# A change to a kernel

A Trainium2 kernel in raw Bass. Each change is traced through the code before it is run; then its result is given, and at the end why.

## The inputs

From the reference program:

~~~python
kernel_name = 'mk_macaron_d1_jaxref_r8_72aaf0'
_drawn_inputs = setup_inputs
def setup_inputs(seed: int=0):
    np.random.seed(seed)
    _w = jnp.asarray
    def _L0_attn_setup():
        import jax, jax.numpy as jnp
        import numpy as np
        N_HEADS = 16
        ROPE_BASE = 10000.0
        def _rope(x):
            B, L, H, Dh = x.shape
            half = Dh // 2
            inv_freq = 1.0 / ROPE_BASE ** (jnp.arange(0, half, dtype=jnp.float32) / half)
            ang = jnp.arange(L, dtype=jnp.float32)[:, None] * inv_freq[None, :]
            cos = jnp.concatenate([jnp.cos(ang), jnp.cos(ang)], axis=-1).astype(x.dtype)
            sin = jnp.concatenate([jnp.sin(ang), jnp.sin(ang)], axis=-1).astype(x.dtype)
            cos = cos[None, :, None, :]
            sin = sin[None, :, None, :]
            x1, x2 = (x[..., :half], x[..., half:])
            rot = jnp.concatenate([-x2, x1], axis=-1)
            return x * cos + rot * sin
        key = jax.random.key(seed)
        k1, k2, k3 = jax.random.split(key, 3)
        B, L, D = (2, 256, 128)
        x = jax.random.normal(k1, (B, L, D), dtype=jnp.float32)
        w_qkv = jax.random.normal(k2, (3 * D, D), dtype=jnp.float32) * D ** (-0.5)
        w_out = jax.random.normal(k3, (D, D), dtype=jnp.float32) * D ** (-0.5)
        return {'x': x, 'w_qkv': w_qkv, 'w_out': w_out}
    _L0_attn_in = _L0_attn_setup()
    def _L0_ffn_setup():
        import jax, jax.numpy as jnp
        import numpy as np
        B, S, D, E, F = (2, 256, 128, 14, 256)
        key = jax.random.key(seed)
        k = jax.random.split(key, 4)
        h = jax.random.normal(k[0], (B, S, D), dtype=jnp.float32)
        router_w = jax.random.normal(k[1], (D, E), dtype=jnp.float32) * 0.02
        w1 = jax.random.uniform(k[2], (E, D, F), dtype=jnp.float32, minval=-1.0, maxval=1.0) * float(np.sqrt(6.0 / D))
        w2 = jax.random.uniform(k[3], (E, F, D), dtype=jnp.float32, minval=-1.0, maxval=1.0) * float(np.sqrt(6.0 / F))
        b1 = jnp.zeros((E, F), dtype=jnp.float32)
        b2 = jnp.zeros((E, D), dtype=jnp.float32)
        return {'h': h, 'router_w': router_w, 'w1': w1, 'b1': b1, 'w2': w2, 'b2': b2}
    _L0_ffn_in = _L0_ffn_setup()
    _d = {'L0_attn_x': _L0_attn_in['x'], 'L0_attn_w_qkv': _L0_attn_in['w_qkv'], 'L0_attn_w_out': _L0_attn_in['w_out'], 'L0_ffn_router_w': _L0_ffn_in['router_w'], 'L0_ffn_w1': _L0_ffn_in['w1'], 'L0_ffn_b1': _L0_ffn_in['b1'], 'L0_ffn_w2': _L0_ffn_in['w2'], 'L0_ffn_b2': _L0_ffn_in['b2']}
    _x0 = _d['L0_attn_x']
    _d['L0_attn_x'] = jax.random.normal(jax.random.fold_in(jax.random.key(seed), 1), (4, 1024, 128), dtype=_x0.dtype)
    del _x0
    return _d
def setup_inputs(seed=0):
    import zlib
    import numpy as np
    out = dict(_drawn_inputs(seed))
    spreads = {'L0_ffn_b1': (0.0, 0.711), 'L0_ffn_b2': (0.0, 0.684)}
    factors = {}
    for name, (base, spread) in spreads.items():
        noise = np.random.default_rng([zlib.crc32(name.encode()), seed]).standard_normal(out[name].shape)
        drawn = base * np.exp(spread * noise) if base else spread * noise
        out[name] = jnp.asarray(drawn.astype(out[name].dtype))
    for name, factor in factors.items():
        out[name] = (out[name] * factor).astype(out[name].dtype)
    return out
~~~

## The kernel

This version passes the check below. Parts that the changes do not touch are left out, as marked.

~~~python
import concourse.bass as bass
from concourse import mybir
from contextlib import ExitStack
FP32 = mybir.dt.float32
BF16 = mybir.dt.bfloat16
ALU = mybir.AluOpType
ACT = mybir.ActivationFunctionType
AX = mybir.AxisListType
P = 128
B, L, D = 4, 1024, 128
H, DH = 16, 8
LT = L // P
HALF = 512
NC = L // HALF
GH = 4
NG = H // GH
EPS = 1e-5
SCALE = float(DH) ** -0.5
STACK = 9 * DH
SHIFT = 96
KROWS = SHIFT + 3
SLOTS = 4
E, F = 14, 256
FC = F // P
TILES = B * LT
HT = TILES // 2
RING = 6
HR = -(-(HT + E - 1) // RING)
ROUNDS = 2 * HR
BLOCKS = ROUNDS * RING
HB = BLOCKS // 2
W1, B1 = 0, F
W2 = B1 + FC
B2 = W2 + FC * D
WX = B2 + D
assert ROUNDS % 2 == 0 and 2 * RING % 4 == 0
STORES = 12 * 16
SHARED = 2 * GH * L + B * LT * D + 3 * L
class Memory:
    def __init__(self, nc, ctx):
        self.nc, self.ctx = nc, ctx
    def sb(self, name, shape, dt=FP32):
        return self.ctx.enter_context(self.nc.sbuf_tensor(name, shape, dt))
    def ps(self, name, shape, dt=FP32):
        return self.ctx.enter_context(self.nc.psum_tensor(name, shape, dt))
    def sem(self, name):
        return self.ctx.enter_context(self.nc.semaphore(name))
def over_batches(eng, batch):
    batch(0)
    with eng.Fori(1, B) as b:
        batch(b)
def wait_past(eng, sem, value):
    if not isinstance(value, int) or value > 0:
        eng.wait_ge(sem, value)
# ... lines 55 to 61 left out
        def _(sp):
            sp.dma_start(m.x[:, 0, :, :], x[0, :, :].rearrange("(i p) d -> p i d", p=P)).then_inc(m.x_loaded[0], 16)
            sp.dma_start(m.router[:, :], router).then_inc(m.router_loaded, 16)
            sp.dma_start(m.b1_rows[:, :], b1.rearrange("e (c p) -> (e c) p", p=P)).then_inc(m.bias_loaded, 16)
            sp.dma_start(m.consts[:, :], consts).then_inc(m.consts_loaded, 16)
            for b in range(1, B):
                sp.dma_start(m.x[:, b, :, :], x[b, :, :].rearrange("(i p) d -> p i d", p=P)).then_inc(m.x_loaded[b], 16)
            sp.wait_ge(zeros_set, 1)
            for h in range(2):
                sp.dma_start(m.slots_in[h].rearrange("n p d -> p n d"), m.zeros[:, :].unsqueeze(1).to_broadcast([P, HB, D]))\
                    .then_inc(m.slots_cleared, 16)
        @block.gpsimd
        def _(pool):
            pool.memset(m.ident[:, :], 0.0).then_inc(id_step, 1)
            pool.memset(m.minus_half[:, :], -0.5).then_inc(set_step, 1)
            pool.memset(m.ones_bf[:, :], 1.0).then_inc(set_step, 1)
            pool.wait_ge(id_step, 1)
            pool.affine_select(out=m.ident[:, :], in_=m.ident[:, :], compare_op=ALU.not_equal, fill=1.0,
                               base=0, pattern=[[-1, P]], channel_multiplier=1).then_inc(id_step, 1)
            pool.wait_ge(set_step, 2)
            pool.affine_select(out=m.upper[:, :], in_=m.ones_bf[:, :], compare_op=ALU.is_ge, fill=0.0,
                               base=0, pattern=[[1, P]], channel_multiplier=-1).then_inc(set_step, 1)
            pool.wait_ge(id_step, 2)
            pool.wait_ge(set_step, 3)
        @block.vector
        def _(dve):
            dve.memset(m.zeros[:, :], 0.0).then_inc(zeros_set, 1)
            dve.memset(m.ones[:, :], 1.0).then_inc(ones_set, 1)
            dve.wait_ge(ones_set, 1)
# ... lines 91 to 103 left out
def chunk_stats(dve, m, b, c):
    for i in range(4 * c, 4 * c + 4):
        dve.bn_stats(m.stats[:, b * LT + i, :], m.x[:, b, i, :]).then_inc(m.stats_done, 1)
def layer_norm_step(dve, m, sems, h):
# ... lines 108 to 112 left out
    s, d, v, q = (m.ln_tmp[:, n, ts] for n in range(4))
    dve.tensor_tensor(s, mean0, mean1, ALU.add).then_inc(step, 1)
    dve.tensor_tensor(d, mean0, mean1, ALU.subtract).then_inc(step, 1)
    dve.tensor_tensor(v, dev0, dev1, ALU.add).then_inc(step, 1)
    dve.wait_ge(step, 7 * h + 3)
    dve.tensor_tensor(q, d, d, ALU.mult).then_inc(step, 1)
    dve.tensor_scalar(m.mean[:, ts], s, 0.5, None, ALU.mult).then_inc(step, 1)
    dve.wait_ge(step, 7 * h + 5)
    dve.scalar_tensor_tensor(out=d, in0=q, scalar=D / 4.0, in1=v, op0=ALU.mult, op1=ALU.add).then_inc(step, 1)
    dve.wait_ge(step, 7 * h + 6)
    dve.tensor_scalar(m.veps[:, ts], d, 1.0 / D, EPS, ALU.mult, ALU.add).then_inc(step, 1)
def layer_norm_roots(pool, m, sems, h):
    pool.wait_ge(sems.ln_step, 7 * h + 7)
    for b in range(h * B // 2, (h + 1) * B // 2):
        bs = slice(b * LT, (b + 1) * LT)
        pool.tensor_tensor(m.rstd[:, bs], m.veps[:, bs], m.minus_half[:, bs], ALU.pow).then_inc(sems.rstd_done, 1)
def normalise_tile(dve, m, b, i, xn, xn_done):
    t = b * LT + i
    dve.tensor_scalar(xn, m.x[:, b, i, :], m.mean[:, t:t + 1], m.rstd[:, t:t + 1], ALU.subtract, ALU.mult).then_inc(xn_done, 1)
class LayerNorm:
    def __init__(self, mem):
        self.ln_step = mem.sem("ln_step")
        self.rstd_done = mem.sem("rstd_done")
class Router:
    CHUNKS = TILES // 4
    CHOICE, SHIFTED, ROUTING = 5, 6, 23
# ... lines 139 to 155 left out
    def chunks(self, h):
        return range(h * self.CHUNKS // 2, (h + 1) * self.CHUNKS // 2)
    def normalise(self, dve, h):
        for b in range(h * B // 2, (h + 1) * B // 2):
            dve.wait_ge(self.rstd_done, b + 1)
            for i in range(LT):
                normalise_tile(dve, self.m, b, i, self.m.rows[:, b, i, :], self.xn_done)
    def turn(self, pe, c, banks):
        m = self.m
        pe.wait_ge(self.xn_done, 4 * c + 4)
        wait_past(pe, self.kept, c - len(banks) + 1)
        for t in range(4):
            last = pe.transpose(banks[c % len(banks)][:, t * P:(t + 1) * P], m.rows[:, c * 4 // LT, (4 * c + t) % LT, :],
                                m.ident[:, :])
        last.then_inc(self.turned, 1)
    def keep(self, copy, eng, c, banks):
        eng.wait_ge(self.turned, c + 1)
        wait_past(eng, self.logits_done, c - 3)
        copy(self.m.fxnT[:, c % 4, :], banks[c % len(banks)]).then_inc(self.kept, 1)
    def project(self, pe, c):
        m = self.m
        pe.wait_ge(self.kept, c + 1)
        for t in range(4):
            last = pe.matmul(self.logits[:, 4 * c + t, :], m.fxnT[:, c % 4, t * P:(t + 1) * P], m.router[:, :],
                             start=True, stop=True)
        last.then_inc(self.logits_done, 1)
    def sum_choices(self, pe, h):
        m = self.m
        pe.wait_ge(self.r, h * self.ROUTING + self.CHOICE)
        choice = m.choice[:, h * HT:(h + 1) * HT, :].rearrange("p t e -> p (t e)")
        pe.matmul(self.prefix, m.upper[:, :], choice, start=True, stop=True)
        pe.matmul(self.totals, m.ones_bf[:, :], choice, start=True, stop=True).then_inc(self.prefixed, 1)
    def exps(self, act, h):
        act.wait_ge(self.r, h * self.ROUTING + self.SHIFTED)
        ts = slice(h * HT, (h + 1) * HT)
        act.activation(self.m.rt[3][:, ts, :], self.m.rt[2][:, ts, :], ACT.Exp).then_inc(self.exped, 1)
    def scatter(self, pool, b):
        m = self.m
        h = b // (B // 2)
        pool.wait_ge(self.placed, h + 1)
        for t in range(b * LT, (b + 1) * LT):
            pool.indirect_dma_start(m.slots_in[h].rearrange("n p d -> (n p) d"), bass.IndirectOffsetOnAxis(m.slot_i[:, t:t + 1], 0),
                                    m.rows[:, t // LT, t % LT, :], None).then_inc(self.scattered[h], 16)
    def step(self, dve, make, *args, **kw):
        wait_past(dve, self.r, self.count[0])
        make(*args, **kw).then_inc(self.r, 1)
        self.count[0] += 1
    def route(self, dve, h):
        m, CHOICE, SHIFTED, ROUTING = self.m, self.CHOICE, self.SHIFTED, self.ROUTING
        count, placed = self.count, self.placed
        routing = lambda make, *args, **kw: self.step(dve, make, *args, **kw)
        over_e = lambda a: a.unsqueeze(2).to_broadcast([P, HT, E])
        over_t = lambda a: a.unsqueeze(1).to_broadcast([P, HT, E])
# ... lines 209 to 212 left out
        T = [a[:, ts, :] for a in m.rt]
# ... lines 214 to 216 left out
        totals = self.totals.rearrange("p (t e) -> p e t", e=E)
        routing(dve.tensor_reduce, tmax, lg, AX.X, ALU.max)
        routing(dve.tensor_tensor, T[0], lg, over_e(tmax), ALU.is_equal)
        routing(dve.tensor_tensor, T[1], T[0], over_t(m.consts[:, 0:E]), ALU.mult)
        routing(dve.tensor_reduce, tfirst, T[1], AX.X, ALU.max)
        routing(dve.tensor_tensor, choice, over_t(m.consts[:, 0:E]), over_e(tfirst), ALU.is_equal)
        assert count[0] == h * ROUTING + CHOICE
        routing(dve.tensor_tensor, T[2], lg, over_e(tmax), ALU.subtract)
        assert count[0] == h * ROUTING + SHIFTED
        dve.wait_ge(self.prefixed, h + 1)
        tot, cum, base = flip(T[0]), flip(T[1]), flip(T[4])
        routing(dve.tensor_copy, tot, totals)
        routing(dve.tensor_tensor_scan, cum.rearrange("p e t -> p (e t)"), m.ones[:, 0:HT * E],
             tot.rearrange("p e t -> p (e t)"), 0.0, ALU.mult, ALU.add)
        cnt, nb, bend, t1, t2 = (m.per_e[:, h, n, :] for n in range(5))
        routing(dve.tensor_reduce, cnt, tot, AX.X, ALU.add)
        routing(dve.tensor_tensor, base, cnt.unsqueeze(2).to_broadcast([P, E, HT]),
             m.consts[:, E:E + HT].unsqueeze(1).to_broadcast([P, E, HT]), ALU.is_gt)
        routing(dve.tensor_reduce, nb, base, AX.X, ALU.add)
        routing(dve.tensor_tensor_scan, bend, m.ones[:, 0:E], nb, 0.0, ALU.mult, ALU.add)
        routing(dve.tensor_tensor, t1, bend, nb, ALU.subtract)
        routing(dve.scalar_tensor_tensor, out=t2, in0=cum[:, :, HT - 1], scalar=1.0, in1=cnt,
             op0=ALU.add, op1=ALU.subtract)
        routing(dve.scalar_tensor_tensor, out=t1, in0=t1, scalar=float(P), in1=t2, op0=ALU.mult, op1=ALU.subtract)
        routing(dve.tensor_tensor, cum, cum, tot, ALU.subtract)
        routing(dve.tensor_tensor, base, cum, t1.unsqueeze(2).to_broadcast([P, E, HT]), ALU.add)
        routing(dve.tensor_tensor, T[0], prefix, base.rearrange("p e t -> p t e"), ALU.add)
        routing(dve.tensor_tensor, T[1], T[0], choice, ALU.mult)
        routing(dve.tensor_reduce, m.slot_f[:, ts], T[1], AX.X, ALU.add)
        dve.wait_ge(self.r, count[0])
        dve.tensor_copy(m.slot_i[:, ts], m.slot_f[:, ts]).then_inc(placed, 1)
        routing(dve.tensor_tensor, m.block_cmp[:, :, :], bend[0:1, :].unsqueeze(1).to_broadcast([1, HB, E]),
             m.consts[0:1, E + HT:E + HT + HB].unsqueeze(2).to_broadcast([1, HB, E]), ALU.is_le)
        routing(dve.tensor_reduce, m.block_f[:, bs], m.block_cmp[:, :, :], AX.X, ALU.add)
        routing(dve.tensor_scalar, m.block_e[:, :, :].rearrange("o n k -> o (n k)")[:, bs], m.block_f[:, bs],
                float(E - 1), None, ALU.min)
        assert count[0] == (h + 1) * ROUTING
def ffn_stage(nc, mem, name, rt, w1, w2, b2, attention=None, norm=None, out=None):
    m = mem
    sem = lambda s: m.sem(f"{name}_{s}")
    halves = range(2) if attention else range(1, 2)
    w_loaded = sem("experts_loaded")
    bias_turned, bias_kept = sem("bias_turned"), sem("bias_kept")
    out_turned, out_kept = sem("heads_turned"), sem("headsT_kept")
    out_done, out_added = sem("out_projected"), sem("out_added")
    gathered = [sem(f"rows_gathered{c}") for c in range(NC * B)]
    round_loaded = [sem(f"round{i}_loaded") for i in range(2)]
    round_stored = [sem(f"round{i}_stored") for i in range(2)]
    block_turned, block_kept = sem("block_turned"), sem("block_kept")
    w_copied = sem("block_weights_copied")
    hidden_done, gelu_done = sem("hidden_done"), sem("gelu_done")
    y_done, y_kept = sem("y_done"), sem("y_kept")
    combined = sem("combined")
    w_turned, w_kept, w_rotated = sem("weights_transposed"), sem("weights_copied"), sem("weights_rotated")
    UP, DOWN, KEEP = 2, 4, 5
    turn_banks = [m.st[0][:, :], m.st[1][:, :]]
    own = [m.st[0][:, :], m.st[1][:, :]] + [m.mx[i][:, j * HALF:(j + 1) * HALF] for i in range(2) for j in range(2)]
    yb = [m.av[i % 2][:, 0:D] for i in range(RING)]
    assert len(own) == RING
    def blocks(eng, step):
        for k in range(2 * RING):
            step(k, k)
        with eng.Fori(1, BLOCKS // (2 * RING)) as it:
            for i in range(2 * RING):
                step(it * 2 * RING + i, i)
    def late(k, n):
        return not isinstance(k, int) or k >= n
    with nc.Block() as block:
        @block.sync
        def _(sp):
            sp.dma_start(m.wx[:, :, W1:W1 + F], w1.rearrange("e p f -> p e f")).then_inc(w_loaded, 16)
            for c in range(FC):
                sp.dma_start(m.wx[:, :, W2 + c * D:W2 + (c + 1) * D],
                             w2[:, c * P:(c + 1) * P, :].rearrange("e p d -> p e d")).then_inc(w_loaded, 16)
            sp.dma_start(m.wx[:, :, B2:B2 + D], b2.unsqueeze(0).to_broadcast([P, E, D])).then_inc(w_loaded, 16)
            if attention:
                attention_loads(sp, m, *attention)
            def load(n):
                h, at = n // HR, n % HR * RING
                sp.dma_start(m.xblk[:, n % 2, :, :], m.slots_in[h][at:at + RING, :, :].rearrange("n p d -> p n d"))\
                    .then_inc(round_loaded[n % 2], 16)
            if not attention:
                sp.wait_ge(out_done, NC)
            sp.wait_ge(rt.scattered[0], 16 * HT)
            load(0)
            load(1)
            for n in range(ROUNDS):
                if n + 2 < ROUNDS:
                    if n + 2 == HR:
                        sp.wait_ge(rt.scattered[1], 16 * HT)
                    sp.wait_ge(block_turned, RING * (n + 1))
                    load(n + 2)
                sp.wait_ge(y_kept, RING * (n + 1))
                h, at = n // HR, n % HR * RING
                sp.dma_start(m.slots_out[h][at:at + RING, :, :].rearrange("n p d -> p n d"), m.yblk[:, n % 2, :, :])\
                    .then_inc(round_stored[n % 2], 16)
            for i in range(2):
                sp.wait_ge(round_stored[i], 16 * ROUNDS // 2)
            if out is not None:
                for b in range(B):
                    sp.wait_ge(combined, LT * (b + 1))
# ... lines 318 to 320 left out
        def _(pool):
# ... lines 322 to 325 left out
            for b in range(B):
                rt.scatter(pool, b)
                if b == 0 and not attention:
                    layer_norm_roots(pool, m, rt, 1)
            for t in range(TILES):
                if t % HT == 0:
                    rounds = HR * (t // HT + 1)
                    pool.wait_ge(round_stored[0], 16 * ((rounds + 1) // 2))
                    pool.wait_ge(round_stored[1], 16 * (rounds // 2))
                pool.indirect_dma_start(m.rows[:, t // LT, t % LT, :], None, m.slots_out[t // HT].rearrange("n p d -> (n p) d"),
                                        bass.IndirectOffsetOnAxis(m.slot_i[:, t:t + 1], 0)).then_inc(gathered[t // 4], 16)
            if attention:
                layer_norm_roots(pool, m, norm, 0)
        @block.scalar
        def _(act):
            act.wait_ge(bias_turned, 1)
            act.activation(m.wx[:, :, B1:B1 + FC], m.av[1][:, 0:E * FC].rearrange("p (e c) -> p e c", c=FC),
                           ACT.Copy).then_inc(bias_kept, 1)
            if not attention:
# ... lines 345 to 347 left out
            for h in halves:
                for c in rt.chunks(h):
                    rt.keep(lambda o, i: act.activation(o, i, ACT.Copy), act, c, turn_banks)
                rt.exps(act, h)
            def gelu(k, i):
                act.wait_ge(hidden_done, k + 1)
                if late(k, RING):
                    act.wait_ge(y_done, k - RING + 1)
                for c in range(FC):
                    last = act.activation(m.hid[:, i, c, :], own[i][:, P * (c + 1):P * (c + 2)], ACT.Gelu,
                                          bias=m.wblk[:, i, B1 + c:B1 + c + 1])
                last.then_inc(gelu_done, 1)
            def step(k, n):
                act.wait_ge(block_turned, k + 1)
                act.activation(m.xT[:, n % RING, :], own[n % RING][:, 0:P], ACT.Copy).then_inc(block_kept, 1)
                if late(k, UP):
                    gelu(k - UP, (n - UP) % RING)
            blocks(act, step)
            for k in range(BLOCKS - UP, BLOCKS):
                gelu(k, k % RING)
            if attention:
# ... lines 369 to 371 left out
        def _(pe):
            pe.wait_ge(m.bias_loaded, 16)
            pe.transpose(m.av[1][:, 0:E * FC], m.b1_rows[:, :], m.ident[0:E * FC, 0:E * FC]).then_inc(bias_turned, 1)
            pe.wait_ge(m.router_loaded, 16)
            if not attention:
                for c in range(NC):
                    for t in range(4):
                        last = pe.transpose(m.st[c][:, t * P:(t + 1) * P], m.attn[:, B - 1, 4 * c + t, :], m.ident[:, :])
                    last.then_inc(out_turned, 1)
                for c in range(NC):
                    pe.wait_ge(out_kept, c + 1)
                    for t in range(4):
                        last = pe.matmul(m.av[0][:, t * P:(t + 1) * P] if c == 0 else m.mx[0][:, t * P:(t + 1) * P],
                                         m.pxnT[c][:, t * P:(t + 1) * P], m.wT[:, 3, :], start=True, stop=True)
                    last.then_inc(out_done, 1)
            for h in halves:
                chunks = rt.chunks(h)
                for c in chunks:
                    rt.turn(pe, c, turn_banks)
                    if c > chunks[0]:
                        rt.project(pe, c - 1)
                rt.project(pe, chunks[-1])
                rt.sum_choices(pe, h)
            def turn(k, i, first, n):
                if i == 0:
                    pe.wait_ge(round_loaded[first], 16 * n + 16)
                if late(k, RING):
                    pe.wait_ge(gelu_done, k - RING + 1)
                pe.transpose(own[i][:, 0:P], m.xblk[:, first, i, :], m.ident[:, :]).then_inc(block_turned, 1)
            def up(k, i):
                pe.wait_ge(block_kept, k + 1)
                pe.wait_ge(w_copied, k + 1)
                for c in range(FC):
                    last = pe.matmul(own[i][:, P * (c + 1):P * (c + 2)], m.wblk[:, i, W1 + c * P:W1 + (c + 1) * P],
                                     m.xT[:, i, :], start=True, stop=True)
                last.then_inc(hidden_done, 1)
            def down(k, i):
                pe.wait_ge(gelu_done, k + 1)
                if late(k, 2):
                    pe.wait_ge(y_kept, k - 1)
                for c in range(FC):
                    last = pe.matmul(yb[i], m.hid[:, i, c, :], m.wblk[:, i, W2 + c * D:W2 + (c + 1) * D],
                                     start=(c == 0), stop=(c == FC - 1))
                last.then_inc(y_done, 1)
            def step(k, n):
                turn(k, n % RING, n // RING, k // (2 * RING) if isinstance(k, int) else m.pair[0])
                if late(k, UP):
                    up(k - UP, (n - UP) % RING)
                if late(k, DOWN):
                    down(k - DOWN, (n - DOWN) % RING)
            pe.wait_ge(rt.placed, 2)
            for k in range(2 * RING):
                step(k, k)
            with pe.Fori(1, BLOCKS // (2 * RING)) as it:
                m.pair = [it]
                for i in range(2 * RING):
                    step(it * 2 * RING + i, i)
            for k in range(BLOCKS, BLOCKS + DOWN):
                if k < BLOCKS + UP:
                    up(k - UP, (k - UP) % RING)
                down(k - DOWN, (k - DOWN) % RING)
            if attention:
                pe.wait_ge(m.weights_loaded, 32)
                for t in range(4):
                    last = pe.transpose(m.st[0][:, t * P:(t + 1) * P], m.wT[:, t, :], m.ident[:, :])
                last.then_inc(w_turned, 1)
        @block.vector
        def _(dve):
            if not attention:
                for c in range(NC):
                    dve.wait_ge(out_done, c + 1)
                    xs = m.x[:, B - 1, 4 * c:4 * c + 4, :]
                    src = (m.av[0][:, :], m.mx[0][:, 0:HALF])[c]
                    dve.tensor_tensor(xs, src.rearrange("p (t d) -> p t d", d=D), xs, ALU.add).then_inc(out_added, 1)
                    dve.wait_ge(out_added, c + 1)
                    chunk_stats(dve, m, B - 1, c)
            for h in halves:
                if attention:
                    for b in range(h * B // 2, (h + 1) * B // 2):
                        dve.wait_ge(m.x_loaded[b], 16)
                        for c in range(NC):
                            chunk_stats(dve, m, b, c)
                layer_norm_step(dve, m, rt, h)
            for h in halves:
                rt.normalise(dve, h)
            for h in halves:
                rt.route(dve, h)
            dve.wait_ge(w_loaded, 16 * (2 + FC))
            dve.wait_ge(bias_kept, 1)
            dve.wait_ge(rt.r, rt.count[0])
            def keep(k, n, full):
                dve.wait_ge(y_done, k + 1)
                if full is not None:
                    dve.wait_ge(round_stored[n // RING], full)
                i = n % RING
                dve.tensor_tensor(m.yblk[:, n // RING, i, :], yb[i], m.wblk[:, i, B2:B2 + D], ALU.add).then_inc(y_kept, 1)
            def load_experts(pair, n):
                _, experts[n:n + 4] = nc.values_load_multi_w_load_instructions(
                    m.block_e[0:1, pair, n:n + 4], engines=[mybir.EngineType.DVE], min_val=0, max_val=E - 1)
            experts = [None] * (2 * RING)
            def step(k, n, full):
                if late(k, RING):
                    dve.wait_ge(y_kept, k - RING + 1)
                dve.tensor_copy(m.wblk[:, n % RING, :], m.wx[:, experts[n], :]).then_inc(w_copied, 1)
                if late(k, KEEP):
                    keep(k - KEEP, (n - KEEP) % (2 * RING), full if (n - KEEP) % RING == 0 else None)
            for k in range(2 * RING):
                if k % 4 == 0:
                    load_experts(0, k)
                step(k, k, None)
            with dve.Fori(1, BLOCKS // (2 * RING)) as it:
                for n in range(2 * RING):
                    if n % 4 == 0:
                        load_experts(it, n)
                    step(it * 2 * RING + n, n, it * 16)
            for n in range(2 * RING - KEEP, 2 * RING):
                keep(BLOCKS - 2 * RING + n, n, None)
            if attention:
                dve.wait_ge(w_kept, 1)
                for half, src, sign in ((0, 1, -1.0), (1, 0, 1.0)):
                    for n in range(2):
                        o = m.wrT[:, n, :].rearrange("p (h s d) -> p h s d", s=2, d=DH // 2)[:, :, half, :]
                        i = m.wT[:, n, :].rearrange("p (h s d) -> p h s d", s=2, d=DH // 2)[:, :, src, :]
                        dve.tensor_scalar(o, i, sign, None, ALU.mult).then_inc(w_rotated, 1)
            dve.wait_ge(rt.exped, 2)
            rt.step(dve, dve.tensor_reduce, m.psum_e[:, :], m.rt[3][:, :, :], AX.X, ALU.add)
            rt.step(dve, dve.reciprocal, m.tmax[:, :], m.psum_e[:, :])
            rt.step(dve, dve.tensor_scalar, m.half_p[:, :], m.tmax[:, :], 0.5, None, ALU.mult)
            dve.wait_ge(rt.r, rt.count[0])
            for q in range(NC * B):
                b, c = q // NC, q % NC
                dve.wait_ge(gathered[q], 16 * 4)
                for i in range(4 * c, 4 * c + 4):
                    t = LT * b + i
                    dve.scalar_tensor_tensor(out=m.x[:, b, i, :], in0=m.rows[:, b, i, :], scalar=m.half_p[:, t:t + 1],
                                             in1=m.x[:, b, i, :], op0=ALU.mult, op1=ALU.add).then_inc(combined, 1)
                if attention:
                    dve.wait_ge(combined, 4 * (q + 1))
                    chunk_stats(dve, m, b, c)
                    if q == NC * B // 2 - 1:
                        layer_norm_step(dve, m, norm, 0)
def project_stage(nc, mem, norm):
    m = mem
    v_set = m.sem("v_groups_set")
    rstd_done = norm.rstd_done
    shift_done = m.sem("norm_shift_done")
    xn_done = m.sem("xn_done")
    xn_turned = m.sem("xn_turned")
    xnT_done = m.sem("xnT_done")
# ... lines 521 to 531 left out
    def third(eng, q, n, done):
        b, c = q // NC, q % NC
        cs = slice(c * HALF, (c + 1) * HALF)
        eng.tensor_tensor(m.parts[b % 2][:, n, 2, cs], m.rest[c][:, n, :], m.parts[b % 2][:, n, 1, cs],
                          ALU.subtract).then_inc(done, 1)
    def second(act, q):
        b, c = q // NC, q % NC
        for n in range(2):
            act.wait_ge(rest1, 2 * q + n + 1)
            act.activation(m.parts[b % 2][:, n, 1, c * HALF:(c + 1) * HALF], m.rest[c][:, n, :],
                           ACT.Copy).then_inc(mid_done, 1)
    def rests(pool, q):
        b, c = q // NC, q % NC
        for n in range(2):
            pool.wait_ge(hi_done, 2 * q + n + 1)
            wait_past(pool, (lo_done, klo_done)[n], q - 1)
            pool.tensor_tensor(m.rest[c][:, n, :], m.roped[c][:, n, :], m.parts[b % 2][:, n, 0, c * HALF:(c + 1) * HALF],
                               ALU.subtract).then_inc(rest1, 1)
    def store_batch(sp, b):
        for part in range(3):
            if part < 2:
                sp.wait_ge((hi_done, mid_done)[part], 4 * b + 4)
            else:
                sp.wait_ge(lo_done, 2 * b + 2)
                sp.wait_ge(klo_done, 2 * b + 2)
            store_part(sp, m, b, part)
    pairs = [(m.mx[n][:, 0:HALF], m.mx[n][:, HALF:]) for n in range(2)]
    with nc.Block() as block:
        @block.vector
        def _(dve):
            def shift(b):
                dve.wait_ge(rstd_done, b + 1)
                bs = slice(b * LT, (b + 1) * LT)
                dve.scalar_tensor_tensor(out=m.shift[:, bs], in0=m.mean[:, bs], scalar=-1.0, in1=m.rstd[:, bs],
                                         op0=ALU.mult, op1=ALU.mult).then_inc(shift_done, 1)
# ... lines 567 to 570 left out
            for q in range(NC * B):
# ... lines 572 to 580 left out
                for n in range(2):
                    dve.wait_ge(scaled, 4 * q + 2 * n + 2)
                    wait_past(dve, rest1, 2 * (q - 2) + n + 1)
                    dve.tensor_tensor(m.roped[c][:, n, :], m.tcos[c][:, n, :], m.tsin[c][:, n, :], ALU.add).then_inc(roped, 1)
                if q > 0:
                    dve.wait_ge(mid_done, 2 * q)
                    third(dve, q - 1, 1, klo_done)
        @block.tensor
        def _(pe):
            def turn(q):
                b, c = q // NC, q % NC
                pe.wait_ge(xn_done, 4 * q + 4)
                wait_past(pe, xnT_done, q - 1)
                for t in range(4):
                    last = pe.transpose(m.st[c][:, t * P:(t + 1) * P], m.xn[b % 2][:, 4 * c + t, :], m.ident[:, :])
                last.then_inc(xn_turned, 1)
            def pair(q, n):
                wait_past(pe, scaled, 4 * (q - 1) + 2 * n + 2)
                x = m.pxnT[q % 2][:, :]
                pe.matmul(pairs[n][0], m.wT[:, n, :], x, start=True, stop=True)
                pe.matmul(pairs[n][1], m.wrT[:, n, :], x, start=True, stop=True).then_inc(proj_done, 1)
            turn(0)
            for q in range(NC * B):
                pe.wait_ge(xnT_done, q + 1)
                pair(q, 0)
                if q + 1 < NC * B:
                    turn(q + 1)
                pair(q, 1)
                wait_past(pe, v_kept, q - 1)
                for t in range(4):
                    last = pe.matmul(m.av[q % 2][:, t * P:(t + 1) * P], m.pxnT[q % 2][:, t * P:(t + 1) * P], m.wT[:, 2, :],
                                     start=True, stop=True)
                last.then_inc(v_done, 1)
        @block.scalar
        def _(act):
            def chunk_norm(q):
                b = q // NC
                act.wait_ge(shift_done, b + 1)
                wait_past(act, xn_turned, q - 3)
                for i in range(q % NC * 4, q % NC * 4 + 4):
                    t = b * LT + i
                    act.activation(m.xn[b % 2][:, i, :], m.x[:, b, i, :], ACT.Identity, bias=m.shift[:, t:t + 1],
                                   scale=m.rstd[:, t:t + 1]).then_inc(xn_done, 1)
            def keep(q):
                act.wait_ge(xn_turned, q + 1)
                wait_past(act, v_done, q - 1)
                act.activation(m.pxnT[q % 2][:, :], m.st[q % 2][:, :], ACT.Copy).then_inc(xnT_done, 1)
            chunk_norm(0)
            chunk_norm(1)
            keep(0)
            for q in range(NC * B):
                b, c = q // NC, q % NC
                cs = slice(c * HALF, (c + 1) * HALF)
                if q + 1 < NC * B:
                    keep(q + 1)
                if q + 2 < NC * B:
                    chunk_norm(q + 2)
# ... lines 638 to 644 left out
                act.wait_ge(v_done, q + 1)
                act.activation(m.v[:, b, 4 * c:4 * c + 4, :], m.av[q % 2][:, :].rearrange("p (t d) -> p t d", d=D),
                               ACT.Copy).then_inc(v_kept, 1)
        @block.gpsimd
# ... lines 649 to 662 left out
        def _(sp):
            store_batch(sp, 0)
            store_batch(sp, 1)
            sp.wait_ge(stored[0], STORES)
            sp.wait_ge(m.rows_set, 48)
            for u in range(2):
                load_stack(sp, m, 0, u)
    last = NC * B - 1
    def finish_act(act):
        second(act, last)
    def finish_pool(pool):
        rests(pool, last)
        pool.wait_ge(mid_done, 2 * last - 1)
        third(pool, last - 1, 0, lo_done)
        for n in range(2):
            pool.wait_ge(mid_done, 2 * last + n + 1)
            third(pool, last, n, (lo_done, klo_done)[n])
    def finish_sp(sp):
        for b in range(2, B):
            store_batch(sp, b)
        for i in range(2):
            sp.wait_ge(m.parts_stored[i], B // 2 * STORES)
    return finish_act, finish_pool, finish_sp
def store_part(sp, m, b, part):
    for copy in range(3):
        sp.dma_start(m.q_store(b, part, copy), m.parts[b % 2][:, 0, part, :]).then_inc(m.parts_stored[b % 2], 16)
    sp.dma_start(m.k_store(b, part), m.parts[b % 2][:, 1, part, :]).then_inc(m.parts_stored[b % 2], 16)
def load_stack(sp, m, b, u):
    sp.dma_start(m.qs[0:STACK, u, :, :], m.stack_q(b, u)).then_inc(m.stack_loaded[u], 16)
    for copy in range(3):
        rows = slice(3 * DH * copy, 3 * DH * (copy + 1))
        sp.dma_start(m.ks[rows, u, :, :], m.stack_k(b, u)).then_inc(m.stack_loaded[u], 16)
def attention_stage(nc, mem, rt, last_parts):
# ... lines 696 to 710 left out
    ITEMS = GH * LT
    BODY_POS = range(2, LT + 2)
    LATE_POS = 4
    EARLY = ITEMS - 4 * LATE_POS
    BODY = ITEMS + 1
    FIRST = ITEMS + EARLY
    WIDE_FROM = 2
    CH = GH * NC
    SHIFT_LOADED = 16 * 3
    ROUTES = {(4, 1): [("turn", 0)], (5, 0): [("turn", 1), ("project", 0)], (5, 1): [("turn", 2), ("project", 1)],
              (6, 0): [("turn", 3), ("project", 2)], (6, 1): [("project", 3)], (7, 1): [("sum", None)]}
    route_bank = [m.mx[1][:, 0:HALF]]
    def schedule(has_next, has_second):
        out = {p: [] for p in BODY_POS}
        for k, p in enumerate(BODY_POS):
            if k < LATE_POS and has_next:
                out[p] += [("max", 1, EARLY + 4 * k + j) for j in range(4)]
            elif k >= LATE_POS and has_second:
                out[p] += [("max", 2, 4 * (k - LATE_POS) + j) for j in range(4)]
        if has_next:
            out[LATE_POS + 2].insert(2 if has_second else 0, ("shift", 1, 0))
        out[LT + 1].insert(2 if has_second else 0, ("avt", 0, 0))
        if has_next and not has_second:
            rest = [("heads" if k < NC else "out", 0, (b, k % NC)) for b in range(B - 1) for k in range(2 * NC)]
            for k, p in enumerate(range(LT - 2, LT + 2)):
                out[p] += rest[k * len(rest) // 4:(k + 1) * len(rest) // 4]
        return out
    def own_turns(turns):
        return [t for t in turns if t[0] != "shift"]
    def first_turn(b, u):
        short = EARLY - 2 * NC * (B - 1) if isinstance(b, int) and b == B - 1 and u == NG - 1 else 0
        return FIRST + BODY * (NG * b + u) - short
    def place(b, u, ahead):
        return (b + 1, u + ahead - NG) if u + ahead >= NG else (b, u + ahead)
    def turn_pe(pe, b, u, n, turn, slot):
        kind, ahead, j = turn
# ... lines 747 to 762 left out
        elif kind == "out":
            for t in range(4):
                last = pe.matmul(out[:, t * P:(t + 1) * P], m.pxnT[j[1]][:, t * P:(t + 1) * P], m.wT[:, 3, :],
                                 start=True, stop=True)
        else:
            pe.wait_ge(av_kept, 2 * (4 * bb + uu) + 3)
            for qt in range(LT):
# ... lines 770 to 772 left out
    def turn_dve(dve, b, u, n, turn, slot):
# ... lines 774 to 776 left out
        if kind == "shift":
            dve.wait_ge(shift_made, g + 1)
            if not (isinstance(g, int) and g == 0):
                pb, pu = (bb, uu - 1) if uu else (bb - 1, NG - 1)
                dve.wait_ge(shift_loaded[pu], SHIFT_LOADED * (pb + 1))
# ... lines 782 to 789 left out
        elif kind == "out":
            xs = m.x[:, j[0], 4 * j[1]:4 * j[1] + 4, :]
            dve.tensor_tensor(xs, src[:, 0:HALF].rearrange("p (t d) -> p t d", d=D), xs, ALU.add).then_inc(turn_free, 1)
            dve.wait_ge(turn_free, n + 1)
            chunk_stats(dve, m, *j)
# ... lines 795 to 802 left out
    def score_bank(b, u, s, c, h):
        n = CH * (s - WIDE_FROM) + GH * c + h
        if not (isinstance(b, int) and (b, u) == (B - 1, NG - 1)) or n < 0:
            return m.st[h % 2][:, :], 2
        banks = [m.st[0][:, :], m.st[1][:, :]] + [m.mx[0][:, j * HALF:(j + 1) * HALF] for j in range(2)]
        return banks[n % 4], (2 if n < 2 else None if n < 4 else 4)
    def scores(pe, b, u, s, c, h):
        k = CH * (LT * (4 * b + u) + s) + GH * c + h
        bank, before = score_bank(b, u, s, c, h)
        if before is None:
            pe.wait_ge(turn_free, first_turn(B - 1, NG - 1))
        elif not isinstance(k, int) or k >= 2:
            pe.wait_ge(exp_done, k - before + 1)
        if s == 0 and c == 0 and h == 0:
            pe.wait_ge(shift_loaded[u], SHIFT_LOADED * (b + 1))
        pe.matmul(bank, m.ks[0:KROWS, u, h, s * P:(s + 1) * P], m.qs[0:KROWS, u, h, c * HALF:(c + 1) * HALF],
                  start=True, stop=True).then_inc(score_full, 1)
    def product(pe, b, u, s, c):
        g = 4 * b + u
        if s == 0 and c == 0:
            pe.wait_ge(v_ready, g + 1)
            pe.wait_ge(av_kept, 2 * g + 1)
        pe.wait_ge(exp_done, CH * (LT * g + s) + GH * (c + 1))
        for h in range(GH):
            last = pe.matmul(m.av[c][32 * h:32 * h + 32, :], m.vgroup[:, u % 2, s, h, :],
                             m.probs[:, s % 2, h, c * HALF:(c + 1) * HALF], start=(s == 0), stop=(s == LT - 1))
        last.then_inc(pv_done, 1)
# ... lines 830 to 852 left out
    def step_of(b, u, pos):
        return (b, u, pos) if pos < LT else (*place(b, u, 1), pos - LT)
    def body_pe(pe, b, u, has_next, has_second):
        k = 0
        for pos, turns in schedule(has_next, has_second).items():
            position_pe(pe, b, u, pos, turns, first_turn(b, u) + k, first_turn(0, u) + k if has_next else 0, has_next)
            k += len(own_turns(turns))
    def body_act(act, b, u, has_next):
        for pos in BODY_POS:
            for c in range(NC):
                if pos < LT or has_next:
                    exps(act, *step_of(b, u, pos), c, range(2))
                if pos == LT:
                    act.wait_ge(pv_done, 2 * (LT * (4 * b + u) + LT - 1) + c + 2)
                    act.activation(m.avs[:, c, :], m.av[c][:, :], ACT.Copy).then_inc(av_kept, 1)
                if pos < LT or has_next:
                    exps(act, *step_of(b, u, pos), c, range(2, GH))
        if not has_next:
            rt.exps(act, 0)
    def exps(act, b, u, s, c, heads):
        for h in heads:
            act.wait_ge(score_full, CH * (LT * (4 * b + u) + s) + GH * c + h + 1)
            act.activation(m.probs[:, s % 2, h, c * HALF:(c + 1) * HALF], score_bank(b, u, s, c, h)[0], ACT.Exp,
                           scale=SCALE).then_inc(exp_done, 1)
    def first_turns():
        alone = [("max", 0, j) for j in range(ITEMS)] + [("max", 1, j) for j in range(2)] + [("shift", 0, 0)]
        alone += [("max", 1, j) for j in range(2, EARLY // 2)]
        ahead = [("max", 1, j) for j in range(EARLY // 2, EARLY)]
        return [alone, ahead[:EARLY // 4], ahead[EARLY // 4:]]
    def bodies(f):
        def run(eng):
            with eng.Fori(0, B - 1) as b:
                for u in range(NG):
                    f(eng, b, u, True, True)
            for u in range(NG):
                f(eng, B - 1, u, u < NG - 1, u < NG - 2)
        return run
    def load_shift(sp, b, u):
        sp.wait_ge(shift_turned, NG * b + u + 1)
        g = NG * b + u
        sp.dma_start(m.shift_rows[b, u, :, :, :, :].rearrange("a c p r -> (a c) p r"),
                     m.m3T[:, :].rearrange("k (p r) -> k p r", p=3)).then_inc(shift_stored, 16)
        sp.wait_ge(shift_stored, 16 * (g + 1))
        for part in range(3):
            sp.dma_start(m.qs[SHIFT + part:SHIFT + part + 1, u, :, :].rearrange("o h (q a r) -> o (h q) a r", q=LT, a=4),
                         m.shift_rows[b, u, :, :, part:part + 1, :].rearrange("a c o r -> o c a r")).then_inc(shift_loaded[u], 16)
    def last_maximum(b, u):
        if isinstance(b, int) and b == 0 and u == 0:
            return ITEMS - 1
        pb, pu = (b, u - 1) if u else (b - 1, NG - 1)
        return first_turn(pb, pu) + 4 * LATE_POS - 1
    with nc.Block() as block:
        @block.tensor
        def _(pe):
            pe.sem_inc(pv_done, 1)
            alone, *ahead = first_turns()
            for n, turn in enumerate(own_turns(alone)):
                for _ in turn_pe(pe, 0, 0, n, turn, n % 2):
                    pass
            n = len(own_turns(alone))
            for pos, turns in enumerate(ahead):
                position_pe(pe, 0, 0, pos, turns, n, n, True)
                n += len(own_turns(turns))
            bodies(body_pe)(pe)
# ... lines 917 to 922 left out
            def body(eng, b, u, has_next, has_second):
                k = 0
                if not has_next:
                    layer_norm_step(eng, m, rt, 0)
                    rt.normalise(eng, 0)
                    for c in rt.chunks(0):
                        rt.keep(eng.tensor_copy, eng, c, route_bank)
                    rt.route(eng, 0)
                for turn in [t for x in schedule(has_next, has_second).values() for t in x]:
                    turn_dve(eng, b, u, first_turn(b, u) + k, turn, (first_turn(0, u) + k) % 2 if has_next else 0)
                    k += len(own_turns([turn]))
            bodies(body)(dve)
        @block.scalar
        def _(act):
            finish_act(act)
            act.sem_inc(av_kept, 1)
            for s in range(2):
                for c in range(NC):
                    exps(act, 0, 0, s, c, range(GH))
            bodies(lambda eng, b, u, has_next, _: body_act(eng, b, u, has_next))(act)
        @block.gpsimd
        def _(pool):
            def copy_v(b, u):
                pool.tensor_copy(m.vgroup[:, u % 2, :, :, 0:DH],
                                 m.v[:, b, :, u * GH * DH:(u + 1) * GH * DH].rearrange("p t (h d) -> p t h d", d=DH))\
                    .then_inc(v_ready, 1)
            def split_maxima(b, u):
# ... lines 950 to 960 left out
                pool.wait_ge(split, 4 * g + 3)
                pool.tensor_tensor(parts[1], m.zeros[:, 0:ITEMS], m.mrest[:, :], ALU.add).then_inc(split, 1)
                pool.wait_ge(split, 4 * g + 4)
                pool.tensor_tensor(parts[2], m.mrest[:, :], parts[1], ALU.subtract).then_inc(shift_made, 1)
# ... lines 965 to 967 left out
            def body(eng, b, u, has_next, _):
                if has_next:
                    eng.wait_ge(pv_done, 2 * LT * (4 * b + u) + 1)
                    copy_v(*place(b, u, 1))
                    split_maxima(*place(b, u, 1))
                else:
                    layer_norm_roots(eng, m, rt, 0)
            bodies(body)(pool)
        @block.sync
        def _(sp):
            finish_sp(sp)
            load_shift(sp, 0, 0)
            def body(eng, b, u, has_next, has_second):
                if has_second:
                    load_stack(eng, m, *place(b, u, 2))
                if has_next:
                    load_shift(eng, *place(b, u, 1))
            bodies(body)(sp)
            for s in range(SLOTS):
                sp.wait_ge(shift_loaded[s], SHIFT_LOADED * B)
def program(nc, x, w_qkv, w_out, router, w1, b1, w2, b2, cos, sin, consts, out):
    with ExitStack() as ctx:
        m = Memory(nc, ctx)
        q_parts = nc.dram_tensor("q_parts", (B, H, STACK, L), BF16, kind="Internal").ap()
        k_parts = nc.dram_tensor("k_parts", (B, H, 3 * DH, L), BF16, kind="Internal").ap()
        m.shift_rows = nc.dram_tensor("shift_rows", (B, NG, 4, GH * LT, 3, 32), BF16, kind="Internal").ap()
        def q_store(b, part, copy):
            r = (3 * part + copy) * DH
            return q_parts[b, :, r:r + DH, :]
        def k_store(b, part):
            return k_parts[b, :, part * DH:(part + 1) * DH, :]
        def stack_q(b, u):
            return q_parts[b, u * GH:(u + 1) * GH, :, :].rearrange("h r t -> r h t")
        def stack_k(b, u):
            return k_parts[b, u * GH:(u + 1) * GH, :, :].rearrange("h r t -> r h t")
# ... lines 1003 to 1020 left out
        m.xblk, m.yblk = (scratch[:, n * 2 * RING * D:(n + 1) * 2 * RING * D].rearrange("p (s r d) -> p s r d", s=2, d=D)
                          for n in range(2))
# ... lines 1023 to 1035 left out
        m.av = [m.ps(f"av{i}", [P, HALF]) for i in range(2)]
        routing = m.sb("routing", [P, 5 * TILES * E])
        shared = m.sb("shared", [P, SHARED])
        at = [0]
        def take(n):
            at[0] += n
            assert at[0] <= SHARED
            return shared[:, at[0] - n:at[0]]
# ... lines 1044 to 1055 left out
        m.hid = take(RING * F).rearrange("p (r c t) -> p r c t", r=RING, c=FC)
        m.fxnT = shared[:, SHARED - 3 * L:SHARED - 3 * L + 4 * HALF].rearrange("p (c t) -> p c t", c=4)
        m.wblk = take(RING * WX).rearrange("p (r w) -> p r w", r=RING)
# ... lines 1059 to 1075 left out
        m.block_e = m.sb("block_experts", [1, ROUNDS // 2, 2 * RING], mybir.dt.int32)
        m.psum_e = m.sb("exp_sums", [P, TILES])
        m.half_p = m.sb("half_probability", [P, TILES])
        m.slots_in, m.slots_out = ([nc.dram_tensor(f"slots_{way}{h}", (HB, P, D), FP32, kind="Internal").ap() for h in range(2)]
# ... lines 1080 to 1096 left out
def rope_tables():
    import numpy as np
    half = DH // 2
    inv = (np.float32(1.0) / np.power(np.float32(10000.0), np.arange(half, dtype=np.float32) / np.float32(half))).astype(np.float32)
    ang = (np.arange(L, dtype=np.float32)[:, None] * inv[None, :]).astype(np.float32)
    cos = np.concatenate([np.cos(ang), np.cos(ang)], axis=-1).astype(np.float32).T
    sin = np.concatenate([np.sin(ang), np.sin(ang)], axis=-1).astype(np.float32).T
    return np.tile(cos, (H, 1)), np.tile(sin, (H, 1))
def shape_constants():
    import numpy as np
    row = np.concatenate([np.arange(E, 0, -1), np.arange(HT) * P, np.arange(HB)]).astype(np.float32)
    return np.tile(row, (P, 1))
_INS = ["L0_attn_x", "L0_attn_w_qkv", "L0_attn_w_out", "L0_ffn_router_w", "L0_ffn_w1", "L0_ffn_b1", "L0_ffn_w2", "L0_ffn_b2"]
def kernel(**inputs):
# ... lines 1111 to 1118 left out
    for name, a in given:
        a = _np.ascontiguousarray(a)
        arrays[f"in_{name}_dram"] = a
        args.append(nc.dram_tensor(f"in_{name}_dram", a.shape, _mybir.dt.from_np(a.dtype), kind="ExternalInput").ap())
    out = nc.dram_tensor("out_0_dram", (B, L, D), FP32, kind="ExternalOutput").ap()
# ... lines 1124 to 1127 left out
~~~

## The check

Each version is built for the chip and then run in the instruction-level simulator with its race detector on. The run must end, and the outputs must be finite and agree with the reference within bounds. A version can fail by a data race, a semaphore race, a deadlock, NaN or inf, wrong values, a read of memory that it has not written, or a refusal by the build. The simulator fills memory that was never written with NaN and refuses most reads of bytes that still belong to an earlier tile.

## Change 1, to the kernel above

~~~diff
--- before.py
+++ after.py
@@ -271,7 +271,7 @@
     UP, DOWN, KEEP = 2, 4, 5
     turn_banks = [m.st[0][:, :], m.st[1][:, :]]
     own = [m.st[0][:, :], m.st[1][:, :]] + [m.mx[i][:, j * HALF:(j + 1) * HALF] for i in range(2) for j in range(2)]
-    yb = [m.av[i % 2][:, 0:D] for i in range(RING)]
+    yb = [m.av[n % 2][:, n // 2 % 2 * D:(n // 2 % 2 + 1) * D] for n in range(2 * RING)]
     assert len(own) == RING
     def blocks(eng, step):
         for k in range(2 * RING):
@@ -405,12 +405,13 @@
                     last = pe.matmul(own[i][:, P * (c + 1):P * (c + 2)], m.wblk[:, i, W1 + c * P:W1 + (c + 1) * P],
                                      m.xT[:, i, :], start=True, stop=True)
                 last.then_inc(hidden_done, 1)
-            def down(k, i):
+            def down(k, n):
+                i = n % RING
                 pe.wait_ge(gelu_done, k + 1)
-                if late(k, 2):
-                    pe.wait_ge(y_kept, k - 1)
+                if late(k, 4):
+                    pe.wait_ge(y_kept, k - 3)
                 for c in range(FC):
-                    last = pe.matmul(yb[i], m.hid[:, i, c, :], m.wblk[:, i, W2 + c * D:W2 + (c + 1) * D],
+                    last = pe.matmul(yb[n], m.hid[:, i, c, :], m.wblk[:, i, W2 + c * D:W2 + (c + 1) * D],
                                      start=(c == 0), stop=(c == FC - 1))
                 last.then_inc(y_done, 1)
             def step(k, n):
@@ -418,7 +419,7 @@
                 if late(k, UP):
                     up(k - UP, (n - UP) % RING)
                 if late(k, DOWN):
-                    down(k - DOWN, (n - DOWN) % RING)
+                    down(k - DOWN, (n - DOWN) % (2 * RING))
             pe.wait_ge(rt.placed, 2)
             for k in range(2 * RING):
                 step(k, k)
@@ -429,7 +430,7 @@
             for k in range(BLOCKS, BLOCKS + DOWN):
                 if k < BLOCKS + UP:
                     up(k - UP, (k - UP) % RING)
-                down(k - DOWN, (k - DOWN) % RING)
+                down(k - DOWN, (k - DOWN) % (2 * RING))
             if attention:
                 pe.wait_ge(m.weights_loaded, 32)
                 for t in range(4):
@@ -464,7 +465,7 @@
                 if full is not None:
                     dve.wait_ge(round_stored[n // RING], full)
                 i = n % RING
-                dve.tensor_tensor(m.yblk[:, n // RING, i, :], yb[i], m.wblk[:, i, B2:B2 + D], ALU.add).then_inc(y_kept, 1)
+                dve.tensor_tensor(m.yblk[:, n // RING, i, :], yb[n], m.wblk[:, i, B2:B2 + D], ALU.add).then_inc(y_kept, 1)
             def load_experts(pair, n):
                 _, experts[n:n + 4] = nc.values_load_multi_w_load_instructions(
                     m.block_e[0:1, pair, n:n + 4], engines=[mybir.EngineType.DVE], min_val=0, max_val=E - 1)
~~~

### Trace

1. The diff, hunk by hunk.
- `yb` grows from 6 views (columns 0:D of `m.av[i % 2]`) to 12 views: bank `n % 2`, columns 0:128 or 128:256 by `n // 2 % 2`.
- `down(k, n)`: takes n modulo 12, derives `i = n % RING`, waits `y_kept >= k - 3` from k = 4 instead of `k - 1` from k = 2, and writes `yb[n]`.
- The two callers of `down` pass the index modulo 12.
- `keep` reads `yb[n]`. Semaphores touched: `y_kept` (its wait only). Memory touched: PSUM `m.av[0]`, `m.av[1]`.

2. Sizes. HT = 4*8/2 = 16, so HR = ceil(29/6) = 5, ROUNDS = 10, BLOCKS = 60. `m.av` is `[P, HALF]` fp32, 2 KiB per partition, one bank each. The views give n=0: av0 0:128; 1: av1 0:128; 2: av0 128:256; 3: av1 128:256; 4: av0 0:128 again. Period 4 divides 12, so the wrap at n = 12 is consistent. The operands are [128,128] fp32, legal for a matmul output and for a VectorE read with one PSUM input.

3. Do writer and reader agree on n? PE at step k in the loop passes `(n - DOWN) % 12` with k-4: step 12 gives down(8, 8), step 16 gives down(12, 0). The tail k = 60..63 gives blocks 56..59, with n = 8..11. VectorE's keep gets `(n - KEEP) % (2 * RING)`: step 5 gives keep(0, 0), step 12 gives keep(7, 7), and the tail gives keep(55..59) with n = 7..11. Since 60 is a multiple of 12, 56 % 12 = 8 matches. `m.hid[:, i]` and `m.wblk[:, i]` still use k % 6. The indices agree.

4. Same bytes reused: down(k) writes the view of block k-4. Its wait `y_kept >= k - 3` is met once keep(0..k-4) have incremented. For k = 4 that is `y_kept >= 1`, which is keep(0), the reader of av0 0:128. For k = 12 it is 9, keep(8). In the loop k is symbolic and at least 8, so `late` being always true there is right. The byte reuse closes on that wait.

5. First use of the new columns 128:256. Earlier users of av1 (bias transpose) and, when `attention` is none, av0 (the out projection) are read by ScalarE and VectorE. VectorE does its out adds earlier in its own stream, and passes `dve.wait_ge(bias_kept, 1)` and `dve.wait_ge(rt.r, rt.count[0])` before the first `w_copied`; its waits on `out_added` cover the adds. down(0) follows up(0), which waits `w_copied >= 1`. Where `logits`, `prefix` and `totals` lie is in a left-out part; their printed uses in `route` also precede that wait on `rt.r`. Nothing is left standing there.

6. `start=(c == 0)` in down(2) clears the written bits over the whole bank av0, by the Trainium skill's page on PSUM. Does that harm block 0's result at columns 0:128? Block 0's group ended with its second matmul, before down(2) on the in-order PE, and only bits are cleared, not data. The values survive.

7. Now the same bank with different columns. down(k) writes bank av[k % 2]; so did down(k-2), whose result keep(k-2) reads. The old wait `y_kept >= k - 1` covered keep(0..k-2), so the bank was free. The new wait covers only keep(0..k-4). Does anything else order keep(k-2) before down(k)? For k = 2:
- PE step 6: turn(6), up(4), down(2). down(2) has no `y_kept` wait at all now.
- turn(6) waits `gelu_done >= 1`. up(4) waits `block_kept >= 5` and `w_copied >= 5`. down(2) waits `gelu_done >= 3`.
- VectorE step 4 makes the fifth `w_copied`. keep(0) comes in VectorE step 5, after copy 5, once `y_done >= 1`. So `w_copied >= 5` does not imply keep(0).
- gelu(2) on ScalarE waits `hidden_done >= 3`; its `y_done` wait starts at k = 6, and it never waits on `y_kept`.
No edge runs from keep(0) to down(2).

8. Does an opposite edge exist, from down(2) to keep(0)? keep(0) waits `y_done >= 1`, which is down(0). VectorE step 5's copy needs no `y_kept` wait (k = 5 < RING). So neither direction is ordered: PE may write av0 128:256 while VectorE reads av0 0:128, on all 128 partitions.

9. Middle trip, k = 20. down(20) is in PE step 24, after up(22), which waits `w_copied >= 23`, VectorE step 22's copy. That copy was preceded by `y_kept >= 22 - 5 = 17`, so keep(16) is done; keep(17) and keep(18) lie in steps 22 and 23 after it. The explicit wait is `y_kept >= 17`, the same point. down(20) writes av0 0:128, keep(18) reads av0 128:256. turn(24) adds `gelu_done >= 19`, no help. Last block, k = 59: the wait is 56, while keep(57) reads av1, the bank that down(59) writes. Again unordered.

10. Is overlap plausible in time? VectorE copies `m.wblk` rows of WX = 642 fp32 between keeps, so keeps lag the PE. The added depth exists precisely to let PE run ahead, up to y_done = y_kept + 4. With keep lagging by more than two blocks, down(k) starts while keep(k-2) is pending or running.

11. Severity. The PSUM page says TensorE writing and VectorE reading one bank and quadrant at once raises a collision even at disjoint columns, and must be guarded by bank, not by address. The halves of av0 share bank and quadrants. Values in a simulator would remain right, since bytes are disjoint.

12. Remaining places: `hid` is guarded by `y_done >= k - 5` in gelu; `wblk` by `y_kept >= k - 5`, after down's reads of that slot; `yblk` by `round_stored`. No cycle appears: the new wait is weaker than the old one, so no deadlock. `y_kept` has VectorE as its only incrementer, in order, so its thresholds are unambiguous.

13. Weighing. Indices, byte reuse and bits hold. The one fault is that down(k) and keep(k-2) touch one PSUM bank from two engines with nothing between them, first met at down(2) against keep(0). The forecast is a report of a PSUM bank conflict; the remaining chance of a pass rests on a detector that compares bytes only, or on timing that never overlaps.

Verdict before the run: it fails with a data race (chance of passing: 23 in 100).

### Result

The version failed with a data race.

~~~text
PsumBankConflict: PSUM bank conflict (core 0): DVE READ(av0) and the earlier PE WRITE(av0) both use PSUM bank 6, partitions 0-31, and nothing orders them: the earlier instruction is PE instruction #92 and engine DVE is only synchronized with PE instructions through #82.
Prior Instruction I-715 :  PE Matmult out=[dt.float32@av0_set+128:[[512, 128], [1, 128]]] in=[dt.float32@shared_set+12194:[[15360, 128], [1, 128]], dt.float32@shared_set+9628:[[15360, 128], [1, 128]]] start_tensor_calc=False stop_tensor_calc=True tile_size=(128, 128) tile_position=(0, 0)  update:S[ffn1_y_done]++1
Current Instruction I-1282 : DVE TensorTensor wait:S[ffn1_y_done]>=1 out=[dt.float32@scratch_set+1536:[[3072, 128], [1, 128]]] in=[dt.float32@av0_set:[[512, 128], [1, 128]], dt.float32@shared_set+11038:[[15360, 128], [1, 128]]] op=AluOpType.add  update:S[ffn1_y_kept]++1
~~~

## Trying a fix

Steps 7 and 8 of the trace found it: the read of `av0` waiting `ffn1_y_done>=1` is keep(0), and the write at `av0_set+128` is down(2). DVE knows PE only through #82; #92 is unordered. Bank sharing must happen in finished pairs.

~~~diff
--- before.py
+++ after.py
@@ -272,5 +272,5 @@
     turn_banks = [m.st[0][:, :], m.st[1][:, :]]
     own = [m.st[0][:, :], m.st[1][:, :]] + [m.mx[i][:, j * HALF:(j + 1) * HALF] for i in range(2) for j in range(2)]
-    yb = [m.av[n % 2][:, n // 2 % 2 * D:(n // 2 % 2 + 1) * D] for n in range(2 * RING)]
+    yb = [m.av[n // 2 % 2][:, n % 2 * D:(n % 2 + 1) * D] for n in range(2 * RING)]
     assert len(own) == RING
     def blocks(eng, step):
@@ -410,5 +410,5 @@
                 pe.wait_ge(gelu_done, k + 1)
                 if late(k, 4):
-                    pe.wait_ge(y_kept, k - 3)
+                    pe.wait_ge(y_kept, k - 2 - n % 2)
                 for c in range(FC):
                     last = pe.matmul(yb[n], m.hid[:, i, c, :], m.wblk[:, i, W2 + c * D:W2 + (c + 1) * D],
@@ -462,5 +462,5 @@
             dve.wait_ge(rt.r, rt.count[0])
             def keep(k, n, full):
-                dve.wait_ge(y_done, k + 1)
+                dve.wait_ge(y_done, k + 2 - n % 2)
                 if full is not None:
                     dve.wait_ge(round_stored[n // RING], full)
~~~

Blocks 4j and 4j+1 share `av[0]`, the next two `av[1]`. A keep waits for both downs of its pair, and an even down(k) waits `y_kept >= k - 2`, so a bank changes engine only when whole. Four results still fit. The new risk is a deadlock: keep(k) at DVE step k+5 needs down(k+1), whose `w_copied` and `y_kept` thresholds come from earlier DVE steps. BLOCKS is even, so no pair is left open. Chance of passing: 94 in 100.

The patched version passed the check.

The run confirms that bank-wise pairs satisfy the check; the patched version was not run on a chip. It cures the fault and keeps up to four results in flight. It gives up the overlap of an even block's keep with the next block's down. "Bank sharing must happen in finished pairs" is too strong: the kernel's `y_kept >= k - 1` order also worked. "needs down(k+1)" holds only for even k.

## Why change 1 failed

The rule, from the message and the Trainium skill's page on PSUM: two engines on one bank and quadrant must be ordered, whatever the columns. Before the change each block had a bank to itself, and `pe.wait_ge(y_kept, k - 1)` from `late(k, 2)` emptied that bank before the next write. By that page, accesses that overlap in time on a chip raise `PSUM_COLLISION`, and the colliding read mostly gets wrong data (not run).

The trace in hindsight. The forecast was right. Step 7 decided it, and step 8 ruled out the opposite edge. Recounted: 60 blocks, WX = 642, `y_kept >= 17` at k = 20, 56 at k = 59, all as written.

Step 13's doubt, whether a detector compares only bytes, is settled: it reports the bank with disjoint columns. Step 11's remark that simulated values would stay right was not tested on the failing version, since its run stopped at the conflict. Step 5 rested on left-out lines for where `logits`, `prefix` and `totals` lie. The trace named no second fault, and the patched version met none.

To carry over. When an accumulator is split into column ranges of one PSUM bank to deepen a buffer, count the waits between the TensorE write and the VectorE read per bank and quadrant, not per byte range, in both directions. Filling each bank whole before it is read, and emptying it whole before it is written again, is one order that lets four views in two banks hold four blocks; any other order that leaves no write and read of one bank and quadrant unordered meets the rule too.
